# A change to a kernel

A Trainium2 kernel in raw Bass. Each change is traced through the code before it is run; then its result is given, and at the end why.

## The inputs

From the reference program:

~~~python
kernel_name = 'mk_gps_d2_gnn_r32_e562d3'
~~~

The reference program's inputs, by name, type and shape:

~~~text
x: float32 [625, 256]
src: int32 [20000]
dst: int32 [20000]
L0_gnn_W_l: float32 [256, 256]
L0_gnn_W_r: float32 [256, 256]
L0_gnn_att: float32 [4, 64]
L0_gnn_bias: float32 [256]
L0_gnn_gamma: float32 [256]
L0_gnn_beta: float32 [256]
L0_mix_ln1_g: float32 [256]
L0_mix_ln1_b: float32 [256]
L0_mix_Wx: float32 [256, 256]
L0_mix_bx: float32 [256]
L0_mix_Wq: float32 [32, 4]
L0_mix_Wk: float32 [32, 4]
L0_mix_Wv: float32 [32, 32]
L0_mix_Wo: float32 [256, 256]
L0_mix_bo: float32 [256]
L0_mix_ln2_g: float32 [256]
L0_mix_ln2_b: float32 [256]
L0_mix_W1: float32 [256, 1024]
L0_mix_b1: float32 [1024]
L0_mix_W2: float32 [1024, 256]
L0_mix_b2: float32 [256]
L0_ffn_gate_w: float32 [256, 16]
L0_ffn_gate_b: float32 [16]
L0_ffn_w1: float32 [16, 256, 512]
L0_ffn_w2: float32 [16, 256, 512]
L0_ffn_w3: float32 [16, 512, 256]
L1_gnn_Wq: float32 [256, 256]
L1_gnn_bq: float32 [256]
L1_gnn_Wk: float32 [256, 256]
L1_gnn_bk: float32 [256]
L1_gnn_Wv: float32 [256, 256]
L1_gnn_bv: float32 [256]
L1_gnn_Wskip: float32 [256, 256]
L1_gnn_bskip: float32 [256]
L1_gnn_Wgate: float32 [1, 768]
L1_gnn_bgate: float32 [1]
L1_gnn_ln_w: float32 [256]
L1_gnn_ln_b: float32 [256]
L1_gnn_prelu_a: float32 []
L1_mix_kln_weight: float32 [8, 1, 32]
L1_mix_kln_bias: float32 [8, 1, 32]
L1_mix_vln_weight: float32 [8, 1, 32]
L1_mix_vln_bias: float32 [8, 1, 32]
L1_ffn_ln1_w: float32 [256]
L1_ffn_ln2_w: float32 [256]
L1_ffn_wq: float32 [256, 256]
L1_ffn_wk: float32 [128, 256]
L1_ffn_wv: float32 [128, 256]
L1_ffn_wo: float32 [256, 256]
L1_ffn_router_w: float32 [8, 256]
L1_ffn_w1: float32 [8, 682, 256]
L1_ffn_w2: float32 [8, 256, 682]
L1_ffn_w3: float32 [8, 682, 256]
~~~

## The kernel

This version passes the check below. Parts that the changes do not touch are left out, as marked.

~~~python
from contextlib import ExitStack
import numpy as np
import concourse.bass as bass
from concourse import mybir
ALU = mybir.AluOpType
ACT = mybir.ActivationFunctionType
# ... lines 7 to 12 stand in the diff
N, D, E = 625, 256, 20000
P, T = 125, 5
K2 = D // 128
CHUNKS = [(0, 375, (0, 1, 2)), (375, 250, (3, 4))]
H = 4
HD = D // H
EC = E // P
G = 5
NG = EC // G
NBLK = 8
DH = D // NBLK
KR = 4
FF = 4 * D
NE0, HID0 = 16, 512
NE1, HID1 = 8, 682
BIG = 1e30
OH = N + 1
BANKS = 8
# ... lines 31 to 40 stand in the diff
V_GATEB = len(VECS[0]) * D
V_SIZE0 = V_GATEB + NE0
V_BGATE = len(VECS[1]) * D
V_PRELU = V_BGATE + 1
# ... lines 45 to 56 left out
SLOTS = 128
# ... lines 58 to 64 left out
def after(eng, sem, value):
    if not (isinstance(value, int) and value <= 0):
        eng.wait_ge(sem, value)
# ... lines 68 to 76 left out
def scores_written(which, g, j, b):
    if isinstance(g, int) and g < SINGLE:
        return 16 * (g * G + j) * (1 - which)
    odd = (b + j) % 2
    before = 16 * SINGLE * G * (1 - which) + 8 * (j - SINGLE * G + odd * (1 - 2 * which))
    return g * (8 * G) + before
class Chain:
    def __init__(self, eng, sem, base=0):
        self.eng, self.sem, self.base, self.n = eng, sem, base, 0
    def note(self, ins):
        self.n += 1
        return ins.then_inc(self.sem, 1)
    def fence(self):
        self.eng.wait_ge(self.sem, self.base + self.n)
    def link(self, ins):
# ... lines 92 to 98 stand in the diff
        sems = {}
        def sem(name):
            if name not in sems:
                sems[name] = ctx.enter_context(nc.semaphore(name))
            return sems[name]
        def sb(name, shape, dt=F32):
            return ctx.enter_context(nc.sbuf_tensor(name, shape, dt))
        xl_tab = nc.dram_tensor("xl_tab", [N, D], F32).ap()
        xr_tab = nc.dram_tensor("xr_tab", [N, D], F32).ap()
        row_tab = [nc.dram_tensor(f"row_tab{i}", [N, D], F32).ap() for i in range(2)]
        slot_y = nc.dram_tensor("slot_y", [NBLK0 * SLOTS, D], F32).ap()
        pair_scores = [nc.dram_tensor(f"pair_scores{i}", [N * N, H], F32).ap() for i in range(2)]
# ... lines 111 to 122 left out
        x, xn, ta, tb, tc, td, te = (sb(n, [P, T, D]) for n in ("x", "xn", "ta", "tb", "tc", "td", "te"))
        xlr = sb("xlr", [P, T, 2 * D])
        fa, fb_, fc, fd = (sb(n, [128, K2, N]) for n in ("fa", "fb", "fc", "fd"))
# ... lines 126 to 138 left out
        nblocks, first, upto = sb("nblocks", [P, NE0]), sb("first", [P, NE0]), sb("upto", [P, NE0])
# ... lines 140 to 142 left out
        nblocks_i, bown_i = sb("nblocks_i", [P, NE0], I32), sb("bown_i", [P, NBLK0], I32)
        slotf, sloti = sb("slotf", [P, 2, T]), sb("sloti", [P, 2, T], I32)
        before = sb("before", [P, P], BF16)
# ... lines 146 to 151 stand in the diff
        ids = sb("ids", [SLOTS, 2, 1], I32)
        gpart, gate = sb("gpart", [P, 3, T]), sb("gate", [P, T])
        rmx, rneg, rden, rrec = (sb(n, [P, T * H]) for n in ("rmx", "rneg", "rden", "rrec"))
        rmx_a = sb("rmx_a", [P, T * H])
        srci, dsti, celli = (sb(n, [P, EC], I32) for n in ("srci", "dsti", "celli"))
        srcf, dstf = (sb(n, [P, EC]) for n in ("srcf", "dstf"))
        cellf = tc[:, 0, 0:EC]
        idx_ring = sb("idx_ring", [P, 4, 3, G], I32)
# ... lines 160 to 170 stand in the diff
        assert at + FF // 128 * N <= ARENA
        sdense = arena[0:P, 0:4 * H * N].rearrange("p (s w n h) -> p s w n h", s=2, w=2, h=H)
        at = 4 * H * N
        masked, expd, prob, probT = (arena[0:P, at + i * 3 * N:at + (i + 1) * 3 * N].rearrange("p (s n) -> p s n", s=3)
                                     for i in range(4))
        assert at + 12 * N <= ARENA
        at = 0
        rope = arena[:, at:at + 2 * N].rearrange("p (w n) -> p w n", w=2)
        at += 2 * N
        fq = arena[:, at:at + 2 * K2 * N].rearrange("p (k w n) -> p k w n", k=K2, w=2)
        assert at + 2 * K2 * N <= 4 * H * N
        exw = arena[:, 0:2 * 4 * HID1].rearrange("p (s n) -> p s n", s=2)
# ... lines 183 to 201 left out
        banks = [ctx.enter_context(nc.psum_tensor(f"bank{b}", [128, 512], F32)) for b in range(BANKS)]
# ... lines 203 to 251 left out
        def _(pe):
# ... lines 253 to 266 left out
            def to_fm(name, src):
                for k in range(K2):
                    for c, (off, w, tiles) in enumerate(CHUNKS):
                        bank, done = group((name, k, c))
                        for t in tiles:
                            mm = pe.transpose(bank[:, t * P - off:t * P - off + P],
                                              src[:, t, k * 128:(k + 1) * 128], ident[0:P, 0:P])
                        mm.then_inc(done, 1)
            def linear_tm(name, f, rhs, width, ks=K2):
                for t in range(T):
                    bank, done = group((name, t))
                    for k in range(ks):
                        mm = pe.matmul(bank[0:P, 0:width], f[:, k, t * P:(t + 1) * P], rhs(k),
                                       start=(k == 0), stop=(k == ks - 1))
                    mm.then_inc(done, 1)
            def linear_fm(name, f, weights, m_tiles, ks=K2):
                for m in range(m_tiles):
                    for c, (off, w, _) in enumerate(CHUNKS):
                        bank, done = group((name, m, c))
                        for k in range(ks):
                            mm = pe.matmul(bank[:, 0:w], W(weights, k)[:, m * 128:(m + 1) * 128],
                                           f[:, k, off:off + w], start=(k == 0), stop=(k == ks - 1))
                        mm.then_inc(done, 1)
# ... lines 290 to 295 left out
            pe.wait_ge(sem("w0_in"), 16)
# ... lines 297 to 301 left out
            pe.wait_ge(sem("mixw_in"), 12 * 16)
            for t in range(T):
                bank, done = group(("qv", t))
                for k in range(K2):
                    mm = pe.matmul(bank[0:P, k * 144:k * 144 + 144], fc[:, k, t * P:(t + 1) * P],
                                   mixw[:, :, :].rearrange("p a b -> p (a b)"), start=True, stop=True)
                mm.then_inc(done, 1)
            for c, (off, w, _) in enumerate(CHUNKS):
                bank, done = group(("kT", c))
                for k in range(K2):
                    mm = pe.matmul(bank[0:32, 0:w], mixk[:, k, :], fc[:, k, off:off + w],
                                   start=(k == 0), stop=(k == 1))
                mm.then_inc(done, 1)
            pe.wait_ge(sem("ksoft"), 1)
            bank, done = group("kN")
            for t in range(T):
                mm = pe.transpose(bank[0:P, t * 32:t * 32 + 32], fd[0:32, 0, t * P:(t + 1) * P], ident[0:32, 0:32])
            mm.then_inc(done, 1)
            pe.wait_ge(sem("qsoft"), 1)
            for c, (off, w, tiles) in enumerate(CHUNKS):
                bank, done = group(("qT", c))
                for t in tiles:
                    mm = pe.transpose(bank[0:32, t * P - off:t * P - off + P], te[:, t, 0:32], ident[0:P, 0:P])
                mm.then_inc(done, 1)
# ... lines 326 to 328 left out
            for t in range(T):
                mm = pe.matmul(bank[0:32, 0:D], te[:, t, 32:64], td[:, t, :], start=(t == 0), stop=(t == T - 1))
            mm.then_inc(done, 1)
# ... lines 332 to 345 left out
            pe.wait_ge(sem("w2_in"), 16)
            linear_tm("m2", mlp, lambda k: w2[:, k, :], D, ks=FF // 128)
            REST = N - 512
            all_free()
            pe.wait_ge(sem("zero16"), 1)
            def zeros(first):
                for m in range(T):
                    pe.matmul(banks[m][0:P, 0:512], zero16[0:1, 0:P], zero16[0:1, 0:512], start=first, stop=not first,
                              skip_group_check=True)
                pe.matmul(banks[5][0:P, 0:4 * REST], zero16[0:1, 0:P], zero16[0:1, 0:4 * REST], start=first,
                          stop=not first, skip_group_check=True)
# ... lines 357 to 375 stand in the diff
                ring["n"] = 6
                def turn(i):
                    pe.wait_ge(sem(name + "_prob"), i + 1)
                    for c, off, w, tiles in chunks_upto(tiles_of(steps[i][0])):
                        bank, done = group((name, "pT", i, c))
                        for t in tiles:
                            mm = pe.transpose(bank[0:P, t * P - off:t * P - off + P],
                                              prob[:, i % 3, t * P:(t + 1) * P], ident[0:P, 0:P])
                        mm.then_inc(done, 1)
                def sum_v(i):
# ... lines 386 to 390 left out
                    for t in range(tiles_of(m)):
                        mm = pe.matmul(banks[b][0:P, h * 128:h * 128 + VW], probT[:, i % 3, t * P:(t + 1) * P],
                                       v_rows(t, h), start=(t == 0), stop=(t == tiles_of(m) - 1))
                    mm.then_inc(sem(name + "_sum"), 1)
# ... lines 395 to 408 left out
            def experts(name, nblk, units, w_in, w_out, n_out):
                nu = len(units)
                def row_nodes(b, s):
                    pe.wait_ge(sem(name + "_sel"), b + 1)
                    after(pe, sem(name + "_ids"), b)
                    for q in range(2 * T):
                        mm = pe.matmul(banks[7][:, 0:2], sel[:, s, q, :], node_id[:, q % T, :], start=(q == 0),
                                       stop=(q == 2 * T - 1))
                    mm.then_inc(sem(name + "_nodes"), 1)
                def turn_rows(b, s):
                    pe.wait_ge(sem(f"{name}_xs{s}"), (b - s) * 8 + 16)
                    after(pe, sem(name + "_xsT"), b)
                    for k in range(K2):
                        mm = pe.transpose(banks[0][:, k * 128:(k + 1) * 128], xs[:, s, k * 128:(k + 1) * 128],
                                          ident[:, :])
                    mm.then_inc(sem(name + "_turned"), 1)
                def hidden(b, s):
                    pe.wait_ge(sem(f"{name}_in{s}"), (b - s) * 8 + 16)
                    pe.wait_ge(sem(name + "_xsT"), b + 1)
                    for j, tiles in enumerate(units):
                        buf = j if nu == 2 else s
                        after(pe, sem(name + "_mul"), b * nu + (j - 1))
                        for q in range(2):
                            for i, (m, rows) in enumerate(tiles):
                                for k in range(K2):
                                    mm = pe.matmul(banks[1 + 2 * q + buf][0:rows, i * SLOTS:(i + 1) * SLOTS],
                                                   w_in(s, q, k, m, rows), xsT[:, s, k, :],
                                                   start=(k == 0), stop=(k == 1))
                        mm.then_inc(sem(name + "_hid"), 1)
                def output(b, s):
                    pe.wait_ge(sem(name + f"_wout{s}"), ((b - s) * 8 + 16) * n_out)
                    pe.wait_ge(sem(name + "_mul"), b * nu + nu)
                    after(pe, sem(name + "_ycopied"), b - 1)
                    flat = [x for tiles in units for x in tiles]
                    for m, rows in flat:
                        mm = pe.matmul(banks[5 + s][:, 0:D], hid[0:rows, s, m, :], w_out(s, m), start=(m == 0),
                                       stop=(m == len(flat) - 1))
                    mm.then_inc(sem(name + "_out"), 1)
# ... lines 447 to 477 left out
            pe.wait_ge(sem("w1_in"), 16)
# ... lines 479 to 493 left out
            for k in range(K2):
                bank, done = group(("ckv", k))
                for t in range(T):
                    mm = pe.matmul(bank[:, 0:128], td[:, t, k * 128:(k + 1) * 128], tc[:, t, k * 128:(k + 1) * 128],
                                   start=(t == 0), stop=(t == T - 1))
                mm.then_inc(done, 1)
            read_out(pe, "ckv")
            for t in range(T):
                bank, done = group(("cout", t))
                for k in range(K2):
                    mm = pe.matmul(bank[0:P, k * 128:(k + 1) * 128], fa[:, k, t * P:(t + 1) * P], ckv[:, k, :],
                                   start=True, stop=True)
                mm.then_inc(done, 1)
# ... lines 507 to 534 left out
        def _(dve):
            own = Chain(dve, sem("dve_own"))
# ... lines 537 to 548 left out
            def layernorm(src, dst, eps, done, stats_of=range(T)):
                for t in stats_of:
                    own.note(v.bn_stats(stats[:, t, :], src[:, t, :]))
                own.fence()
                for t in range(T):
                    own.note(v.bn_aggr(mv[:, t, :], stats[:, t, :]))
                own.fence()
                inverse_root(rstd[:, :], mv[:, :, 1], 1.0, eps)
                for t in range(T):
                    v.tensor_scalar(dst[:, t, :], src[:, t, :], mv[:, t, 0:1], rstd[:, t:t + 1], ALU.subtract,
                                    ALU.mult).then_inc(done[0], 1)
                dve.wait_ge(done[0], done[1])
            def affine(dst, layer, g, b, done):
                own.link(v.tensor_tensor(dst[:, :, :], dst[:, :, :], V(layer, g), ALU.mult))
                v.tensor_tensor(dst[:, :, :], dst[:, :, :], V(layer, b), ALU.add).then_inc(done, 1)
            def rmsnorm(src, dst, weight, junk, done):
# ... lines 565 to 569 left out
                for t in range(T):
                    ins = v.scalar_tensor_tensor(dst[:, t, :], src[:, t, :], rstd[:, t:t + 1], Vt(1, weight), ALU.mult,
                                                 ALU.mult)
                ins.then_inc(done, 1)
            def from_fm(name, dst):
                for c, (off, w, _) in enumerate(CHUNKS):
                    bank, freed = got(dve, (name, 1, c))
                    v.tensor_copy(dst[:, 1, off:off + w], bank[:, 0:w]).then_inc(freed, 1)
            def copy_indices(g, b):
                for w, a in enumerate((srci, dsti, celli)):
                    ins = v.tensor_copy(idx_ring[:, b % 4, w, :], a[:, bass.ds(g * G, G)])
# ... lines 581 to 590 stand in the diff
                if not (static and g < 2):
                    for w in range(1 if static and g - 1 <= SINGLE else 2):
                        after(dve, sem(f"scattered{w}"), scores_written(w, g - 1, 0, b - 1))
                v.tensor_reduce(sc_ring[:, s, :, :].rearrange("p g h -> p (g h)"),
                                zl.rearrange("p (a c) -> p a c", c=HD), AX.X, ALU.add).then_inc(sem("scored"), 1)
                if not (static and g + 2 >= NG):
                    copy_indices(g + 2, b + 2)
# ... lines 598 to 608 stand in the diff
                    score_group(g, g, early)
            v.memset(cnt[:, :, :], LOWEST).then_inc(sem("blank"), 1)
            v.memset(zero16[:, :], 0.0).then_inc(sem("zero16"), 1)
            own.note(v.memset(mixw[:, :, :], 0.0))
            v.memset(mixk[:, :, :], 0.0).then_inc(sem("mixw0"), 1)
            dve.wait_ge(sem("x_in"), 16)
            layernorm(x, xn, 1e-5, (sem("xn0"), T))
# ... lines 616 to 619 left out
            own.link(v.scalar_tensor_tensor(cellf[:, :], dstf[:, :], float(N), srcf[:, :], ALU.mult, ALU.add))
            own.link(v.tensor_copy(celli[:, :], cellf[:, :]))
            copy_indices(0, 0)
            copy_indices(1, 1)
            from_fm("xnT0", fa)
# ... lines 625 to 631 stand in the diff
            from_fm("mixhT", fb_)
            dve.wait_ge(sem("fb_in"), 16)
            for c, (off, w, _) in enumerate(CHUNKS):
                bank, freed = got(dve, ("xm", 1, c))
                v.tensor_scalar(fc[:, 1, off:off + w], bank[:, 0:w], fbias[:, FB_BX + 1:FB_BX + 2], None, ALU.add)\
                    .then_inc(freed, 1)
            for t in range(T):
                bank, freed = got(dve, ("qv", t))
                qv = bank[0:P, 0:288].rearrange("p (h c) -> p h c", h=NBLK)
                own.note(v.tensor_copy(te[:, t, 0:32].rearrange("p (h r) -> p h r", h=NBLK), qv[:, :, 0:KR]))
                v.tensor_copy(td[:, t, :].rearrange("p (h c) -> p h c", h=NBLK), qv[:, :, KR:KR + DH])\
# ... lines 643 to 657 left out
            v.tensor_tensor(q4, q4, spread(qst), ALU.subtract).then_inc(sem("qshift"), 1)
# ... lines 659 to 669 left out
            for c, (off, w, _) in enumerate(CHUNKS):
# ... lines 671 to 676 left out
            for c, (off, w, _) in enumerate(CHUNKS):
                bank, freed = got(dve, ("qkv", 1, c))
                v.tensor_copy(fb_[:, 1, off:off + w], bank[:, 0:w]).then_inc(freed, 1)
            for t in range(T):
                bank, freed = got(dve, ("attn", t))
# ... lines 682 to 688 stand in the diff
            score_early(3, 4)
            for t in range(T):
# ... lines 691 to 709 stand in the diff
                dve.wait_ge(sem(f"blank{w}"), T * 16)
            for m in range(T):
                own.note(v.tensor_copy(cnt[:, m, 0:512], banks[m][0:P, :]))
            own.note(v.tensor_copy(cnt[:, 0:4, 512:N], banks[5][0:P, 0:4 * REST].rearrange("p (m n) -> p m n", m=4)))
            v.tensor_copy(cnt[:, 4, 512:N], banks[6][0:P, 0:REST]).then_inc(sem("counts_out"), 1)
            own.fence()
            dve.wait_ge(sem("counts_out"), 1)
            own.link(v.tensor_scalar(nmask[:, :, :], cnt[:, :, :], 0.0, -BIG, ALU.is_equal, ALU.mult))
            def attend(name, take_scores, tiles_of, weigh, guard, dst, beside=None):
# ... lines 719 to 779 left out
            attend("l0", l0_take, all_tiles, True,
                   lambda o, a: v.tensor_scalar(o, a, 1e-16, None, ALU.add), te)
            own.link(v.tensor_tensor(te[:, :, :], te[:, :, :], V(0, "g_bias"), ALU.add))
            v.tensor_scalar(tc[:, :, :], te[:, :, :], 0.0, None, ALU.min).then_inc(sem("elu_min"), 1)
# ... lines 784 to 790 stand in the diff
            own.link(v.tensor_tensor(x[:, :, :], x[:, :, :], tb[:, :, :], ALU.add))
            def route(name, gate_name, ne, nblk, bias, eps):
                for t in range(T):
                    bank, freed = got(dve, (gate_name, t))
                    if bias is None:
                        ins = v.tensor_copy(lg[:, t, 0:ne], bank[0:P, 0:ne])
                    else:
                        ins = v.tensor_tensor(lg[:, t, 0:ne], bank[0:P, 0:ne], bias, ALU.add)
                    ins.then_inc(freed, 1)
# ... lines 800 to 858 left out
            def experts(name, nblk, units, then):
                nu = len(units)
                def select(b, s):
                    after(dve, sem(name + "_nodes"), b - 1)
                    after(dve, sem(name + "_shift"), b)
# ... lines 864 to 869 left out
                def node_ids(b, s):
                    dve.wait_ge(sem(name + "_nodes"), b + 1)
                    after(dve, sem(name + "_turned"), b - 1)
                    v.tensor_copy(ids[:, s, :], banks[7][:, 0:1]).then_inc(sem(name + "_ids"), 1)
                def step(b, s):
# ... lines 875 to 878 left out
                    after(dve, sem(name + "_out"), b - 1)
                    for j, tiles in enumerate(units):
                        buf = j if nu == 2 else s
                        dve.wait_ge(sem(name + "_silu"), b * nu + (j + 1))
                        for i0, m0, n, rows in runs(tiles):
                            ins = v.tensor_tensor(hid[0:rows, s, m0:m0 + n, :],
# ... lines 885 to 887 left out
                        ins.then_inc(sem(name + "_mul"), 1)
                    if not (isinstance(b, int) and b == 0):
                        copy_y(b - 1, 1 - s)
                def copy_y(b, s):
                    dve.wait_ge(sem(name + "_out"), b + 1)
                    if not (isinstance(b, int) and b < 2):
                        dve.wait_ge(sem(f"{name}_stored{s}"), (b - s) * 8)
                    v.tensor_copy(ys[:, s, :], banks[5 + s][:, 0:D]).then_inc(sem(name + "_ycopied"), 1)
                select(0, 0)
                select(1, 1)
                node_ids(0, 0)
                node_ids(1, 1)
                select(2, 0)
# ... lines 901 to 907 stand in the diff
                        dve.wait_ge(sem(name + "_added"), 2 * t + j + 1)
                    if then is not None:
                        then(t)
            layernorm(x, xn, 1e-5, (sem("xn1"), T))
# ... lines 912 to 914 left out
            layernorm(x, xn, 1e-5, (sem("xn2"), T), stats_of=())
            from_fm("xnT2", fa)
            for c, (off, w, _) in enumerate(CHUNKS):
                bank, freed = got(dve, ("gq", 1, c))
                for rows, to in halves(1, off, w):
                    ins = v.tensor_scalar(to, bank[rows, 0:w], fbias[rows, FB_BQ + 1:FB_BQ + 2], None, ALU.add)
                ins.then_inc(freed, 1)
# ... lines 922 to 925 left out
            dve.wait_ge(sem("vec1_in"), 16)
# ... lines 927 to 939 left out
            def beside_l1(i):
# ... lines 941 to 964 left out
                elif i == 14:
                    v.tensor_tensor(td[:, :, :], td[:, :, :], V(1, "kln_b"), ALU.add).then_inc(sem("cmix"), 1)
# ... lines 967 to 970 left out
            attend("l1", from_banks("l1", lambda m, off, w: nmask[:, m, off:off + w], HD ** -0.5, all_tiles),
                   all_tiles, True, lambda o, a: v.tensor_scalar(o, a, 1e-30, None, ALU.max), te, beside_l1)
# ... lines 973 to 975 left out
            for k in range(K2):
                bank, freed = got(dve, ("ckv", k))
                v.scalar_tensor_tensor(ckv[:, k, :], bank[:, 0:128], 1.0 / N, block32[:, :], ALU.mult, ALU.mult)\
                    .then_inc(freed, 1)
            dve.wait_ge(sem("gated"), 1)
            for t in range(T):
# ... lines 982 to 988 stand in the diff
                v.tensor_tensor(x[:, t, :], bank[0:P, 0:D], x[:, t, :], ALU.add).then_inc(freed, 1)
            dve.wait_ge(sem("g1"), 1)
            own.link(v.tensor_scalar(te[:, :, :], ta[:, :, :], 0.0, vec[:, V_PRELU:V_PRELU + 1], ALU.min, ALU.mult))
            own.link(v.scalar_tensor_tensor(ta[:, :, :], ta[:, :, :], 0.0, te[:, :, :], ALU.max, ALU.add))
            read_out(dve, "cout")
            own.link(v.tensor_tensor(x[:, :, :], x[:, :, :], ta[:, :, :], ALU.add))
            layernorm(x, xn, 1e-5, (sem("xn3"), T))
            rmsnorm(xn, ta, "rms1", tb, sem("ah"))
            from_fm("ahT", fa)
            dve.wait_ge(sem("rope_in"), 16)
            for name, f in (("aq", fb_), ("ak", fc)):
# ... lines 1000 to 1014 left out
            for t in range(T):
                bank, freed = got(dve, ("av", t))
                v.tensor_copy(td[:, t, 0:128], bank[0:P, 0:128]).then_inc(freed, 1)
# ... lines 1018 to 1021 left out
            for t in range(T):
                bank, freed = got(dve, ("ao", t))
                v.tensor_tensor(tb[:, t, :], bank[0:P, 0:D], xn[:, t, :], ALU.add).then_inc(freed, 1)
            read_out(dve, "ao")
            rmsnorm(tb, ta, "rms2", td, sem("flat"))
# ... lines 1027 to 1031 left out
        def _(act):
            a = nc.scalar
            def from_fm(name, dst):
                for c, (off, w, _) in enumerate(CHUNKS):
                    bank, freed = got(act, (name, 0, c))
                    a.activation(dst[:, 0, off:off + w], bank[:, 0:w], ACT.Copy).then_inc(freed, 1)
# ... lines 1038 to 1045 left out
            act.wait_ge(sem("fb_in"), 16)
# ... lines 1047 to 1051 left out
            a.activation(te[:, :, 0:32], te[:, :, 0:32], ACT.Exp).then_inc(sem("qexp"), 1)
# ... lines 1053 to 1085 left out
            def experts(name, nblk, units):
                nu = len(units)
                def copy_turned(b, s):
                    act.wait_ge(sem(name + "_turned"), b + 1)
                    after(act, sem(name + "_hid"), (b - 1) * nu)
# ... lines 1091 to 1096 left out
                def step(b, s):
                    static = isinstance(b, int)
                    if not (static and b + 1 >= nblk):
                        copy_turned(b + 1, 1 - s)
                    for j, tiles in enumerate(units):
                        buf = j if nu == 2 else s
                        act.wait_ge(sem(name + "_hid"), b * nu + (j + 1))
                        after(act, sem(name + "_mul"), b * nu + (j - 1))
                        for i0, m0, n, rows in runs(tiles):
                            ins = a.activation(silu[0:rows, buf, i0:i0 + n, :],
                                               banks[1 + buf][0:rows, i0 * SLOTS:(i0 + n) * SLOTS]
                                               .rearrange("p (m n) -> p m n", n=SLOTS), ACT.Silu)
                        ins.then_inc(sem(name + "_silu"), 1)
# ... lines 1110 to 1122 left out
            for c, (off, w, _) in enumerate(CHUNKS):
                bank, freed = got(act, ("gq", 0, c))
                for rows, to in halves(0, off, w):
                    ins = a.activation(to, bank[rows, 0:w], ACT.Identity, bias=fbias[rows, FB_BQ:FB_BQ + 1])
                ins.then_inc(freed, 1)
# ... lines 1128 to 1139 left out
        def _(pool):
            p = nc.gpsimd
            own = Chain(pool, sem("pool_own"))
# ... lines 1143 to 1145 left out
            own.note(p.memset(block32[:, :], 0.0))
            own.fence()
            p.affine_select(out=ident[:, :], in_=ident[:, :], compare_op=ALU.not_equal, fill=1.0, base=0,
# ... lines 1149 to 1154 stand in the diff
                   allow_small_or_imprecise_dtypes=True).then_inc(sem("iotas"), 1)
            p.iota(iota_e[:, :], pattern=[[1, NE0]], base=0, channel_multiplier=0,
                   allow_small_or_imprecise_dtypes=True).then_inc(sem("iotas"), 1)
            own.note(p.affine_select(out=lower[:, :], in_=lower[:, :], compare_op=ALU.is_ge, fill=-BIG,
                                     base=(T - 1) * P, pattern=[[-1, N]], channel_multiplier=1))
            b4 = block4[:, :].rearrange("p (b c) -> p b c", b=NBLK)
            own.link(p.affine_select(out=b4, in_=b4, compare_op=ALU.is_ge, fill=0.0, base=0,
                                     pattern=[[-KR, NBLK], [0, DH]], channel_multiplier=1))
            own.link(p.affine_select(out=b4, in_=b4, compare_op=ALU.is_ge, fill=0.0, base=KR - 1,
                                     pattern=[[KR, NBLK], [0, DH]], channel_multiplier=-1))
# ... lines 1165 to 1167 left out
            own.note(p.affine_select(out=before[:, :], in_=before[:, :], compare_op=ALU.is_gt, fill=0.0, base=0,
                                     pattern=[[1, P]], channel_multiplier=-1))
            own.note(p.affine_select(out=before_e[:, :, :], in_=before_e[:, :, :], compare_op=ALU.is_gt, fill=0.0,
                                     base=0, pattern=[[1, NE0], [-1, NE0]], channel_multiplier=0))
            own.note(p.memset(ones16[:, :], 1.0))
            own.note(p.iota(iota_b[:, :], pattern=[[1, NBLK0]], base=0, channel_multiplier=0,
                            allow_small_or_imprecise_dtypes=True))
            own.fence()
            for q in range(4):
# ... lines 1177 to 1187 stand in the diff
                after(pool, sem(f"scattered{which}"), scores_written(which, g, j, b))
                pool.sem_inc(sem("pool_turn"), 1)
                p.indirect_dma_start(
                    out=pair_scores[which], in_=sc_ring[:, b % 2, j, :], in_offset=None,
                    out_offset=bass.IndirectOffsetOnAxis(ap=idx_ring[:, b % 4, 2, j:j + 1], axis=0))\
                    .then_inc(sem(f"scattered{which}"), 16)
            def turn(g, b):
# ... lines 1195 to 1197 left out
                for j in range(G):
# ... lines 1199 to 1218 left out
            for w in range(2):
                pool.wait_ge(sem(f"scattered{w}"), scores_written(w, NG, 0, NG))
            def choices(name, tab, nblk):
                def gather_rows(b, s):
                    pool.wait_ge(sem(name + "_ids"), b + 1)
                    after(pool, sem(name + "_turned"), b - 1)
                    pool.sem_inc(sem("pool_turn"), 1)
                    p.indirect_dma_start(out=xs[:, s, :], out_offset=None, in_=tab,
                                         in_offset=bass.IndirectOffsetOnAxis(ap=ids[:, s, :], axis=0))\
# ... lines 1228 to 1230 left out
                for s in range(2):
                    pool.wait_ge(sem(f"{name}_stored{s}"), 16 * ((nblk + 1 - s) // 2))
                for t in range(T):
# ... lines 1234 to 1240 stand in the diff
                p.memset(fq[(1 - q) * HD:(2 - q) * HD, :, q, :], 0.0).then_inc(sem("fq_zeros"), 1)
            choices("e1", row_tab[1], NBLK1)
        @block.sync
        def _(sp):
            sp.dma_start(x[:, :, :], x_in.rearrange("(t p) d -> p t d", p=P)).then_inc(sem("x_in"), 16)
            n_lr = WOFF["lr"][1]
            sp.dma_start(wres[:, :, 0:n_lr], w0_in[:, :, 0:n_lr]).then_inc(sem("wlr_in"), 16)
            sp.dma_start(srci[:, :], src_in).then_inc(sem("edges_in"), 16)
            sp.dma_start(dsti[:, :], dst_in).then_inc(sem("edges_in"), 16)
            sp.dma_start(vec[:, 0:V_SIZE0], vec0_in.partition_broadcast(P)).then_inc(sem("vec0_in"), 16)
            sp.dma_start(fbias[:, :], fb_in).then_inc(sem("fb_in"), 16)
            sp.dma_start(wres[:, :, n_lr:W_SIZES[0]], w0_in[:, :, n_lr:]).then_inc(sem("w0_in"), 16)
            sp.wait_ge(sem("mixw0"), 1)
            for q in range(4):
                rows = slice(32 * q, 32 * q + 32)
                sp.dma_start(mixw[rows, q, :], mixw_in[:, 0:KR + DH]).then_inc(sem("mixw_in"), 16)
                for k in range(K2):
                    at = (4 * k + q) * KR
                    sp.dma_start(mixk[rows, k, at:at + KR], mixw_in[:, KR + DH:]).then_inc(sem("mixw_in"), 16)
            cells = [t.rearrange("(m p n) h -> m p (n h)", m=T, p=P) for t in pair_scores]
            def blank_cells(w, tiles):
                for m in tiles:
                    sp.dma_start(cells[w][m], cnt[:, 0:4, :].rearrange("p m n -> p (m n)"))\
                        .then_inc(sem(f"blank{w}"), 16)
            sp.wait_ge(sem("blank"), 1)
            blank_cells(0, range(3))
            read_out(sp, "lr")
            for w, tab in enumerate((xl_tab, xr_tab)):
                sp.dma_start(tab.rearrange("(t p) d -> p t d", p=P), xlr[:, :, w * D:(w + 1) * D])\
                    .then_inc(sem("tables"), 16)
            blank_cells(0, range(3, T))
# ... lines 1272 to 1277 stand in the diff
            for m in range(T):
                if m >= 2:
                    sp.wait_ge(sem("l0_taken"), (m - 1) * H)
                for w in range(2):
                    sp.dma_start(sdense[:, m % 2, w, :, :].rearrange("p n h -> p (n h)"), cells[w][m])\
                        .then_inc(sem(f"sdense{m % 2}"), 16)
            def expert_weights(name, nblk, nu, w_in, w_outs):
                def owned(b, *weights):
                    owner = sp.value_load(bown_i[0:1, bass.ds(b, 1)], min_val=0, max_val=w_in.shape[0] - 1)
                    return [w[bass.ds(owner, 1)].rearrange("e p n -> (e p) n") for w in weights]
                def load_out(b, s):
                    parts = owned(b, *w_outs)
                    after(sp, sem(name + "_out"), b - 1)
# ... lines 1291 to 1293 left out
                def load(b, s):
                    w, = owned(b, w_in)
                    after(sp, sem(name + "_hid"), (b - 1) * nu)
                    sp.dma_start(exw[:, s, 0:w.shape[1]], w).then_inc(sem(f"{name}_in{s}"), 16)
                    if not (isinstance(b, int) and b == 0):
                        load_out(b - 1, 1 - s)
                sp.wait_ge(sem(name + "_owners"), 1)
                block_steps(sp, nblk, load)
                load_out(nblk - 1, (nblk - 1) % 2)
            def store_rows(name, tab, src):
                sp.dma_start(tab.rearrange("(t p) d -> p t d", p=P), src[:, :, :]).then_inc(sem(name + "_tab"), 16)
            sp.wait_ge(sem("xn1"), T)
            store_rows("e0", row_tab[0], xn)
            expert_weights("e0", NBLK0, 1, exp0_in, [exp0o_in])
            sp.wait_ge(sem("e0_slots"), 1)
            sp.dma_start(wres[:, :, 0:W_SIZES[1]], w1_in).then_inc(sem("w1_in"), 16)
            sp.dma_start(vec[:, 0:V_SIZE], vec1_in.partition_broadcast(P)).then_inc(sem("vec1_in"), 16)
            sp.wait_ge(sem("e0_added"), 2 * T)
            sp.dma_start(rope, rope_in).then_inc(sem("rope_in"), 16)
            read_out(sp, "l2", "agg")
            sp.wait_ge(sem("flat"), 1)
            store_rows("e1", row_tab[1], ta)
            expert_weights("e1", NBLK1, 2, exp1_in, [exp1o_in, exp1r_in])
            for t in range(T):
                sp.wait_ge(sem("e1_added"), 2 * t + 2)
                sp.dma_start(out[t * P:(t + 1) * P, :], x[:, t, :]).then_inc(sem("out"), 16)
            sp.wait_ge(sem("out"), T * 16)
def kernel(**inputs):
# ... lines 1322 to 1327 left out
    def columns(v):
# ... lines 1329 to 1344 left out
    def expert(win, wgate, wout, rows):
        n_exp, _, hidden = win.shape
        w_in = np.concatenate([w.reshape(n_exp, K2, 128, hidden).transpose(0, 2, 1, 3).reshape(n_exp, 128, -1)
                               for w in (win, wgate)], axis=2)
        main = hidden // rows * rows
        w_out = wout[:, :main].reshape(n_exp, -1, rows, D).transpose(0, 2, 1, 3).reshape(n_exp, rows, -1)
        return w_in, w_out, wout[:, main:]
    exp0, exp0o, _ = expert(a["L0_ffn_w1"], a["L0_ffn_w2"], a["L0_ffn_w3"], HT0)
    exp1, exp1o, exp1r = expert(a["L1_ffn_w1"].transpose(0, 2, 1), a["L1_ffn_w3"].transpose(0, 2, 1),
                                a["L1_ffn_w2"].transpose(0, 2, 1), HT1)
    arrays = {
# ... lines 1356 to 1361 stand in the diff
        "w0": halves(a["L0_gnn_W_l"], a["L0_gnn_W_r"], a["L0_mix_Wx"], a["L0_mix_Wo"], a["L0_mix_W1"],
                     a["L0_ffn_gate_w"]),
        "w1": halves(a["L1_gnn_Wq"].T, a["L1_gnn_Wk"].T, a["L1_gnn_Wv"].T, a["L1_gnn_Wskip"].T, wq, wq[:, other],
                     wk2, wk2[:, other], a["L1_ffn_wv"].T, a["L1_ffn_wo"].T, a["L1_ffn_router_w"].T),
        "w2": a["L0_mix_W2"].reshape(FF // 128, 128, D).transpose(1, 0, 2),
# ... lines 1367 to 1376 left out
    for name, v in arrays.items():
        v = np.ascontiguousarray(v)
        in_map[f"in_{name}"] = v
        args.append(nc.dram_tensor(f"in_{name}", v.shape, mybir.dt.from_np(v.dtype), kind="ExternalInput").ap())
    args.append(nc.dram_tensor("out_x", (N, D), F32, kind="ExternalOutput").ap())
    build(nc, *args)
    return run_bass_kernel_spmd(nc, [in_map], core_ids=[0]).results[0]["out_x"]
~~~

## The check

Each version is built for the chip and then run in the instruction-level simulator with its race detector on. The run must end, and the outputs must be finite and agree with the reference within bounds. A version can fail by a data race, a semaphore race, a deadlock, NaN or inf, wrong values, a read of memory that it has not written, or a refusal by the build. The simulator fills memory that was never written with NaN and refuses most reads of bytes that still belong to an earlier tile.

## Change 1, to the kernel above

~~~diff
--- before.py
+++ after.py
@@ -7,6 +7,7 @@
 AX = mybir.AxisListType
 F32 = mybir.dt.float32
 BF16 = mybir.dt.bfloat16
+F32R = mybir.dt.float32r
 FP16 = mybir.dt.float16
 I32 = mybir.dt.int32
 U32 = mybir.dt.uint32
@@ -31,10 +32,10 @@
 SINGLE = 10
 LOWEST = -3e38
 VW = 96
-EARLY = 8
-PACED = (NG - 8) // 8
+EARLY, LATE = 8, SINGLE + 2
 EDGE_LINKS = 3
-assert NG % 8 == 0 and EARLY % 4 == 0 and EARLY + 4 + 4 * PACED <= NG - 2
+ROUNDS = [(0, 2), (2, 2), (4, 1)]
+assert (NG - LATE) % 4 == 0 and LATE % 4 == 0 and NG - LATE > 8
 VECS = [["att", "g_bias", "g_gamma", "g_beta", "ln1_g", "ln1_b", "bo", "ln2_g", "ln2_b", "b2"],
         ["bv", "bskip", "wg_skip", "wg_rst", "wg_diff", "ln_w", "ln_b", "kln_w", "kln_b", "vln_w", "vln_b",
          "rms1", "rms2"]]
@@ -92,7 +93,7 @@
         self.note(ins)
         self.fence()
 ARENA = 18436
-def build(nc, x_in, src_in, dst_in, vec0_in, vec1_in, fb_in, w0_in, w1_in, w2_in, mixw_in, exp0_in, exp0o_in,
+def build(nc, x_in, src_in, dst_in, dst_cols_in, vec0_in, vec1_in, fb_in, w0_in, w1_in, w2_in, mixw_in, exp0_in, exp0o_in,
           exp1_in, exp1o_in, exp1r_in, rope_in, out):
     ctx = ExitStack()
     with ctx:
@@ -146,6 +147,7 @@
         ones16 = sb("ones16", [P, P], BF16)
         before_e = sb("before_e", [P, NE0, NE0])
         iota_b = sb("iota_b", [P, NBLK0])
+        node_f = sb("node_f", [P, T])
         iota_s = sb("iota_s", [P, SLOTS], FP16)
         node_id = sb("node_id", [P, T, 2], FP16)
         slot_rel = sb("slot_rel", [P, 2 * T])
@@ -160,11 +162,21 @@
         sc_ring = sb("sc_ring", [P, 2, G, H])
         cnt = sb("cnt", [P, T, N])
         nmask = sb("nmask", [P, T, N], BF16)
-        arena = sb("arena", [128, ARENA])
+        with nc.sbuf_tensor("arena", [128, ARENA], F32) as arena:
+            pass
+        late_pads = [sb("late_pad0", [128, G * D])]
+        late_hi = sb("late_hi", [128, T, D], F32R)
+        late_pads.append(sb("late_pad1", [128, G * D]))
+        late_lo = sb("late_lo", [128, T, D], F32R)
+        late_pads.append(sb("late_pad2", [128, 2 * G * OH]))
+        late_ohT = sb("late_ohT", [128, 2, T, G * P], F32R)
         gat = arena[0:P, 0:4 * G * D].rearrange("p (s w c) -> p s w c", s=2, w=2)
         at = 4 * G * D
         oh = arena[0:P, at:at + 2 * G * OH].bitcast(BF16).rearrange("p (s w g n) -> p s w g n", s=2, w=2, g=G)
         at += 2 * G * OH
+        ohT, xr_hi, xr_lo = late_ohT[0:P], late_hi[0:P], late_lo[0:P]
+        dst_row = fc[0:P, :, :].rearrange("p k n -> p (k n)").bitcast(I32).rearrange("p (s n) -> p s n", s=2)
+        xr_parts = [xr_hi, xr_lo]
         w2 = arena[:, at:at + FF // 128 * D].rearrange("p (k n) -> p k n", n=D)
         at += FF // 128 * D
         mlp = arena[:, at:at + FF // 128 * N].rearrange("p (k n) -> p k n", n=N)
@@ -357,19 +369,42 @@
                 return pe.matmul(banks[6][0:P, 0:REST], zero16[0:1, 0:P], zero16[0:1, 0:REST], start=first,
                                  stop=not first, skip_group_check=True)
             zeros(True)
-            with pe.Fori(0, NG // 4) as i:
+            def count(s, columns):
+                for j in columns:
+                    for m in range(T):
+                        lhsT = oh[:, s, 1, j, m * P:(m + 1) * P]
+                        pe.matmul(banks[m][0:P, 0:512], lhsT, oh[:, s, 0, j, 0:512], start=False, stop=False,
+                                  skip_group_check=True)
+                        rest = banks[5][0:P, m * REST:(m + 1) * REST] if m < 4 else banks[6][0:P, 0:REST]
+                        mm = pe.matmul(rest, lhsT, oh[:, s, 0, j, 512:N], start=False, stop=False,
+                                       skip_group_check=True)
+                return mm
+            with pe.Fori(0, LATE // 4) as i:
                 for b in range(4):
-                    s = b % 2
                     pe.wait_ge(sem("onehot"), i * 4 + (b + 1))
-                    for j in range(G):
-                        for m in range(T):
-                            lhsT = oh[:, s, 1, j, m * P:(m + 1) * P]
-                            pe.matmul(banks[m][0:P, 0:512], lhsT, oh[:, s, 0, j, 0:512], start=False, stop=False,
-                                      skip_group_check=True)
-                            rest = banks[5][0:P, m * REST:(m + 1) * REST] if m < 4 else banks[6][0:P, 0:REST]
-                            mm = pe.matmul(rest, lhsT, oh[:, s, 0, j, 512:N], start=False, stop=False,
-                                           skip_group_check=True)
-                    mm.then_inc(sem("onehot_used"), 1)
+                    count(b % 2, range(G)).then_inc(sem("onehot_used"), 1)
+            def late_group(g, b):
+                s = b % 2
+                pe.wait_ge(sem("onehotT"), g - (LATE - 1))
+                for r, (first, n) in enumerate(ROUNDS):
+                    after(pe, sem("xr_read"), g * len(ROUNDS) + (r - LATE * len(ROUNDS)))
+                    for j in range(n):
+                        for part in range(2):
+                            for t in range(T):
+                                mm = pe.matmul(banks[7][0:P, j * D:(j + 1) * D],
+                                               ohT[:, s, t, (first + j) * P:(first + j + 1) * P],
+                                               xr_parts[part][:, t, :], start=(part == 0 and t == 0),
+                                               stop=(part == 1 and t == T - 1))
+                    mm.then_inc(sem("xr_made"), 1)
+                    if r == 0:
+                        pe.wait_ge(sem("onehot"), g + 1)
+                    mm = count(s, range(first, first + n))
+                mm.then_inc(sem("onehot_used"), 1)
+            for b in range(4):
+                late_group(LATE + b, b)
+            with pe.Fori(LATE // 4 + 1, NG // 4) as i:
+                for b in range(4):
+                    late_group(i * 4 + b, b)
             zeros(False).then_inc(sem("counted"), 1)
             pe.wait_ge(sem("counts_out"), 1)
             def attend(name, scores, v_rows, tiles_of):
@@ -581,10 +616,14 @@
                 ins.then_inc(sem("indices"), 1)
             def score_group(g, b, ch):
                 s = b % 2
-                static = isinstance(g, int)
                 dve.wait_ge(sem(f"gathered{s}"), (g - s) * (G * 16) + 2 * G * 16)
                 zl, zr = gat[:, s, 0, :], gat[:, s, 1, :]
                 ch.link(v.tensor_tensor(zl, zl, zr, ALU.add))
+                finish_scores(g, b, ch, zr)
+            def finish_scores(g, b, ch, zr):
+                s = b % 2
+                static = isinstance(g, int)
+                zl = gat[:, s, 0, :]
                 ch.link(v.scalar_tensor_tensor(zr, zl, 0.2, zl, ALU.mult, ALU.max))
                 ch.link(v.tensor_tensor(zl.rearrange("p (g c) -> p g c", g=G), zr.rearrange("p (g c) -> p g c", g=G),
                                         Vt(0, "att").unsqueeze(1).to_broadcast([P, G, D]), ALU.mult))
@@ -598,11 +637,38 @@
             def onehots(g, b):
                 s = b % 2
                 after(dve, sem("onehot_used"), g - 1)
-                for j in range(G):
+                onehot_columns(g, s, range(G)).then_inc(sem("onehot"), 1)
+            def onehot_columns(g, s, columns):
+                for j in columns:
                     for w, a in enumerate((srcf, dstf)):
                         ins = v.tensor_scalar(oh[:, s, w, j, :], iota_n[:, :], a[:, bass.ds(g * G + j, 1)], None,
                                               ALU.is_equal)
-                ins.then_inc(sem("onehot"), 1)
+                return ins
+            def onehots_by_node(g, b):
+                s = b % 2
+                dve.wait_ge(sem(f"dst_row{s}"), g * 8 + (16 - 8 * (LATE + s)))
+                after(dve, sem("xr_made"), g * len(ROUNDS) - len(ROUNDS) * (LATE + 1))
+                for t in range(T):
+                    ins = v.tensor_scalar(ohT[:, s, t, :], dst_row[:, s, :], node_f[:, t:t + 1], None, ALU.is_equal)
+                ins.then_inc(sem("onehotT"), 1)
+            def late_group(g, b, ch):
+                s = b % 2
+                more = not (isinstance(g, int) and g + 1 >= NG)
+                if more:
+                    onehots_by_node(g + 1, b + 1)
+                dve.wait_ge(sem(f"late{s}"), g * (8 * G) + (16 * G - 8 * G * (LATE + s)))
+                for r, (first, n) in enumerate(ROUNDS):
+                    dve.wait_ge(sem("xr_made"), g * len(ROUNDS) + (r + 1 - LATE * len(ROUNDS)))
+                    zl = gat[:, s, 0, first * D:(first + n) * D]
+                    v.tensor_tensor(zl, zl, banks[7][0:P, 0:n * D], ALU.add).then_inc(sem("xr_read"), 1)
+                    if more:
+                        if r == 0:
+                            dve.wait_ge(sem("onehot_used"), g)
+                        ins = onehot_columns(g + 1, 1 - s, range(first, first + n))
+                if more:
+                    ins.then_inc(sem("onehot"), 1)
+                dve.wait_ge(sem("xr_read"), g * len(ROUNDS) + (1 - LATE) * len(ROUNDS))
+                finish_scores(g, b, ch, tc[:, :, :].rearrange("p t d -> p (t d)"))
             early = Chain(dve, sem("edge_own"))
             def score_early(*groups):
                 for g in groups:
@@ -625,7 +691,7 @@
             for t in range(T):
                 bank, freed = got(dve, ("lr", t))
                 v.tensor_copy(xlr[:, t, :], bank[0:P, :]).then_inc(freed, 1)
-            layernorm(xn, ta, 1e-5, (sem("ln1"), T))
+            layernorm(xn, ta, 1e-5, (sem("ln"), T))
             dve.wait_ge(sem("vec0_in"), 16)
             affine(ta, 0, "ln1_g", "ln1_b", sem("mixh"))
             own.note(v.tensor_tensor(tb[:, :, :], xn[:, :, :], V(0, "bo"), ALU.add))
@@ -682,7 +748,7 @@
                 v.tensor_tensor(tb[:, t, :], bank[0:P, 0:D], tb[:, t, :], ALU.add).then_inc(freed, 1)
             read_out(dve, "attn")
             score_early(2)
-            layernorm(tb, ta, 1e-5, (sem("ln2"), T))
+            layernorm(tb, ta, 1e-5, (sem("ln"), 2 * T))
             affine(ta, 0, "ln2_g", "ln2_b", sem("h2"))
             own.link(v.tensor_tensor(tb[:, :, :], tb[:, :, :], V(0, "b2"), ALU.add))
             from_fm("h2T", fb_)
@@ -691,19 +757,32 @@
                 bank, freed = got(dve, ("m2", t))
                 v.tensor_tensor(tb[:, t, :], bank[0:P, 0:D], tb[:, t, :], ALU.add).then_inc(freed, 1)
             read_out(dve, "m2")
-            score_early(*range(5, EARLY))
-            def scores_and_onehots(z, n, o, per, ch):
-                for b in range(n):
-                    score_group(z + b, b, ch)
-                    for c in range(per):
-                        onehots(o + (b * per + c), c % 2)
-            dve.wait_ge(sem("iotas"), 4)
-            scores_and_onehots(EARLY, 4, 0, 2, early)
-            with dve.Fori(0, PACED) as i:
-                scores_and_onehots(i * 4 + (EARLY + 4), 4, i * 8 + 8, 2,
-                                   Chain(dve, sem("edge_own"), i * (4 * EDGE_LINKS) + (EARLY + 4) * EDGE_LINKS))
-            for z in range(EARLY + 4 + 4 * PACED, NG):
-                score_group(z, z, Chain(dve, sem("edge_own"), z * EDGE_LINKS))
+            dve.wait_ge(sem("iotas"), 5)
+            for g in range(5, EARLY):
+                score_early(g)
+                onehots(g - 5, (g - 5) % 2)
+            onehots(3, 1)
+            for g in range(EARLY, LATE):
+                score_early(g)
+                for o in range(2):
+                    onehots((g - EARLY) * 2 + 4 + o, o)
+            xr = xlr[:, :, D:2 * D]
+            own.link(v.tensor_copy(xr_hi, xr))
+            own.link(v.tensor_tensor(xr_lo, xr, xr_hi.bitcast(F32), ALU.subtract))
+            onehots(LATE, 0)
+            onehots_by_node(LATE, 0)
+            late0 = LATE * EDGE_LINKS
+            per = EDGE_LINKS - 1
+            ch = Chain(dve, sem("edge_own"), late0)
+            for b in range(4):
+                late_group(LATE + b, b, ch)
+            with dve.Fori(LATE // 4 + 1, NG // 4 - 1) as i:
+                ch = Chain(dve, sem("edge_own"), i * (4 * per) + (late0 - LATE * per))
+                for b in range(4):
+                    late_group(i * 4 + b, b, ch)
+            ch = Chain(dve, sem("edge_own"), late0 + (NG - 4 - LATE) * per)
+            for b in range(4):
+                late_group(NG - 4 + b, b, ch)
             REST = N - 512
             dve.wait_ge(sem("counted"), 1)
             for w in range(2):
@@ -784,7 +863,7 @@
             dve.wait_ge(sem("elu_exp"), 1)
             own.link(v.scalar_tensor_tensor(te[:, :, :], te[:, :, :], 0.0, tc[:, :, :], ALU.max, ALU.add))
             own.link(v.scalar_tensor_tensor(te[:, :, :], te[:, :, :], -1.0, xn[:, :, :], ALU.add, ALU.add))
-            layernorm(te, ta, 1e-5, (sem("ln_g0"), T))
+            layernorm(te, ta, 1e-5, (sem("ln"), 3 * T))
             affine(ta, 0, "g_gamma", "g_beta", sem("g0"))
             dve.wait_ge(sem("g0"), 1)
             own.link(v.tensor_tensor(x[:, :, :], x[:, :, :], ta[:, :, :], ALU.add))
@@ -901,7 +980,7 @@
                 block_steps(dve, nblk, step)
                 copy_y(nblk - 1, (nblk - 1) % 2)
                 for t in range(T):
-                    dve.wait_ge(sem(f"{name}_back{t}"), 2 * 16)
+                    dve.wait_ge(sem(f"back{t}"), 2 * 16 * (1 + int(name[1])))
                     for j in range(2):
                         v.scalar_tensor_tensor(x[:, t, :], yg[:, j, t, :], wtop[:, t, j:j + 1], x[:, t, :],
                                                ALU.mult, ALU.add).then_inc(sem(name + "_added"), 1)
@@ -982,7 +1061,7 @@
                 own.note(v.scalar_tensor_tensor(te[:, t, :], ta[:, t, :], gate[:, t:t + 1], te[:, t, :], ALU.mult,
                                                 ALU.add))
             own.fence()
-            layernorm(te, ta, 1e-5, (sem("ln_g1"), T))
+            layernorm(te, ta, 1e-5, (sem("ln"), 4 * T))
             affine(ta, 1, "ln_w", "ln_b", sem("g1"))
             for t in range(T):
                 bank, freed = got(dve, ("cout", t))
@@ -1149,6 +1228,8 @@
                             pattern=[[-1, 128]], channel_multiplier=1).then_inc(sem("ident"), 2)
             p.iota(iota_n[:, :], pattern=[[1, OH]], base=0, channel_multiplier=0,
                    allow_small_or_imprecise_dtypes=True).then_inc(sem("iotas"), 1)
+            p.iota(node_f[:, :], pattern=[[P, T]], base=0, channel_multiplier=1,
+                   allow_small_or_imprecise_dtypes=True).then_inc(sem("iotas"), 1)
             p.iota(iota_s[:, :], pattern=[[1, SLOTS]], base=0, channel_multiplier=0,
                    allow_small_or_imprecise_dtypes=True).then_inc(sem("iotas"), 1)
             p.iota(node_id[:, :, :], pattern=[[P, T], [0, 2]], base=0, channel_multiplier=1,
@@ -1177,11 +1258,12 @@
                 ins = p.memset(block32[32 * q:32 * q + 32, 32 * q:32 * q + 32], 1.0)
             ins.then_inc(sem("blocks"), 1)
             def gather(g, b, j):
-                for w, tab in enumerate((xl_tab, xr_tab)):
+                late = not isinstance(g, int) or g >= LATE
+                for w, tab in enumerate((xl_tab,) if late else (xl_tab, xr_tab)):
                     p.indirect_dma_start(
                         out=gat[:, b % 2, w, j * D:(j + 1) * D], out_offset=None, in_=tab,
                         in_offset=bass.IndirectOffsetOnAxis(ap=idx_ring[:, b % 4, w, j:j + 1], axis=0))\
-                        .then_inc(sem(f"gathered{b % 2}"), 16)
+                        .then_inc(sem(f"late{b % 2}" if late else f"gathered{b % 2}"), 16)
             def scatter(g, b, j):
                 static = isinstance(g, int)
                 which = 0 if static and g < SINGLE else (b + j) % 2
@@ -1234,7 +1316,7 @@
                     for j in range(2):
                         p.indirect_dma_start(out=yg[:, j, t, :], out_offset=None, in_=slot_y,
                                              in_offset=bass.IndirectOffsetOnAxis(ap=sloti[:, j, t:t + 1], axis=0))\
-                            .then_inc(sem(f"{name}_back{t}"), 16)
+                            .then_inc(sem(f"back{t}"), 16)
             choices("e0", row_tab[0], NBLK0)
             pool.wait_ge(sem("e0_added"), 2 * T)
             for q in range(2):
@@ -1272,6 +1354,16 @@
             sp.dma_start(w2, w2_in).then_inc(sem("w2_in"), 16)
             sp.wait_ge(sem("h2"), 1)
             blank_cells(1, range(T))
+            rows = dst_cols_in.rearrange("(g c) p -> g (c p)", c=G)
+            def dst_rows(g, s):
+                after(sp, sem("onehotT"), g - (LATE + 1))
+                sp.dma_start(dst_row[:, s, :], rows[bass.ds(g, 1), :].rearrange("a n -> (a n)").partition_broadcast(P))\
+                    .then_inc(sem(f"dst_row{s}"), 16)
+            dst_rows(LATE, 0)
+            dst_rows(LATE + 1, 1)
+            with sp.Fori(LATE // 2 + 1, NG // 2) as i:
+                for s in range(2):
+                    dst_rows(i * 2 + s, s)
             for w in range(2):
                 sp.wait_ge(sem(f"scattered{w}"), scores_written(w, NG, 0, NG))
             sp.wait_ge(sem("counts_out"), 1)
@@ -1356,6 +1448,7 @@
         "x": a["x"],
         "src": a["src"].reshape(P, EC),
         "dst": a["dst"].reshape(P, EC),
+        "dst_cols": a["dst"].reshape(P, EC).T,
         "vec0": np.concatenate([v.reshape(-1) for v in l0]),
         "vec1": np.concatenate([v.reshape(-1) for v in l1]),
         "fb": np.concatenate([columns(a[n]) for n in ("L0_mix_bx", "L0_mix_b1", "L1_gnn_bq", "L1_gnn_bk")], axis=1),
~~~

### Trace

1. Hunks in order.
- F32R name; LATE=12, ROUNDS, PACED removed.
- `dst_cols_in` argument; `node_f`.
- `arena` is allocated and released, then pads, `late_hi`, `late_lo` and `late_ohT` are placed; `dst_row` is a view of `fc`.
- PE: `count`, `late_group`, bank 7, semaphores `onehotT`, `xr_read`, `xr_made`.
- DVE: `finish_scores`, `onehot_columns`, `onehots_by_node`, `late_group`, `ln` shared by four layernorms, new main loop, `back{t}`.
- Pool: a fifth iota on `iotas` (`node_f`), `gather` onto `late{s}`.
- SP: `dst_rows` DMAs; host array `dst_cols`.

2. Constants. EC=160, NG=32, LATE=12. The asserts give 20%4=0, 12%4=0 and 20>8, so all hold. The `arrays` order x, src, dst, dst_cols, vec0 matches the signature.

3. Does the overlay land where intended? In floats, `gat` blocks are [s0,w0] 0..1280, [s0,w1] 1280..2560, [s1,w0] 2560..3840 and [s1,w1] 3840..5120. `late_hi` sits at 1280..2560 and `late_lo` at 3840..5120, exactly the two w=1 blocks. The 6260-float pad covers `oh` (5120..11380). `late_ohT` needs 2*5*625=6250, so 11380..17630, or four floats later under 32-byte rounding. It never touches `oh`. It covers `w2` and most of `mlp` (13428..18428).

4. The new tensors end below the old arena's 18436. Anything allocated after them would share the tail of `mlp`. The arena lines that are printed are views; lines 183 to 201 are left out, so this stays open and cannot be counted as a fault.

5. Are the `mlp`/`w2` bytes dead when `ohT` is written? `onehots_by_node(LATE, 0)` comes after `read_out(dve, "m2")`, and those banks were made by the matmuls that read `mlp` and `w2`. The blocks w=1 were last used by groups 10 and 11. Each link of `finish_scores` waits for completion, and the final reduce reads `zl` only. The writes of `xr_hi` and `xr_lo` come after both groups.

6. Do late gathers spare w=1? `enumerate((xl_tab,) if late ...)` writes w=0 only. A register g counts as late. Pool's calling loop is in omitted lines. The printed lines do not prove that the turns for groups below LATE are static.
The wait for `late{s}`: g=12 gives 480+80-480=80, five gathers of 16; g=13 gives 80; g=14 gives 160; g=31, s=1 gives 1240+80-520=800, ten groups. The counts agree. `gathered0` at g=10 is 960, six groups of 160.

7. `dst_row` bytes. `fc[0:P]` holds 1250 floats, which is two slots of 625. Column j*P+p of `rows[g]` is dst[p, 5g+j], matching `ohT` columns `(first + j) * P`. `node_f` = 125t + partition is the node number. Can SP overwrite an `fc` still being read? SP has waited `h2`; DVE reached it after reading the `attn` banks, which PE made after the qv and kT matmuls that read `fc`. h2T goes to `fb_`. No printed layer 0 read follows.

8. SP to DVE counts. g=12 and 13 need no wait and raise `dst_row0` and `dst_row1` to 16. g=14 waits `onehotT` ≥ 1 (group 12 read slot 0), g=31 waits 18 (group 29 done). DVE waits: g=12 gives 16, g=13 gives 16, g=14 gives 32, g=31 gives 248+16-104=160, ten loads. Each slot has its own semaphore and only one load in flight, as the Trainium skill's DMA page asks.

9. One-hot production. `onehots` makes 0,1,2, then 3, then 4..11, then 12: thirteen increments, with parity equal to the slot. Group 2 waits `onehot_used` ≥ 1; group 12 waits 11, so group 10 has left slot 0. PE's Fori over 0..2 counts groups 0..11.

10. PE and DVE handshake, group 12. PE waits `onehotT` ≥ 1, r=0 skips `xr_read`, fills bank 7, `xr_made`=1, then needs `onehot` ≥ 13, already there. DVE issues `onehots_by_node(13)`, waits `late0` 80 and `xr_made` 1, adds, then waits `onehot_used` ≥ 12, reached after group 11. It writes slot 1 of `oh`. PE r=1 waits `xr_read` 1, r=2 waits 2, then `onehot_used`=13. DVE raises `onehot` to 14.
Group 13: `onehots_by_node(14)` waits `xr_made` ≥ 3 and `dst_row0` 32; PE waits `onehotT` 2 and `xr_read` 3. DVE then needs `onehot_used` 13. None of these waits points back at itself.
Middle, g=20: PE waits `xr_read` ≥ 24, eight groups of three; DVE waits `xr_made` 25 and `onehot_used` 20. Last, g=31: `more` is false, PE waits `onehotT` 20 and `onehot` 32, both supplied during group 30. No cycle appears.

11. Does the second start in bank 7 spoil the first? j=1 clears written-bits of the whole bank, as the Trainium skill's PSUM page says, but j=0 has already received all ten matmuls, and its data stays. The next round starts only after `xr_read`, so DVE and PE are apart on bank 7. `count` works in banks 0 to 6, whose bits are untouched by bank 7's clears. `all_free()` precedes the first use.

12. Operands. lhsT is [125,125] and rhs [125,256], both F32R; output 512 fp32 at most, one bank. DVE reads one PSUM and one SBUF input. `tensor_copy` rounds into `xr_hi`, and the remainder goes to `xr_lo` through `bitcast(F32)`, so their sum keeps precision. Whether F32R objects to 125 stationary columns, the Trainium skill does not say; it is a residual risk.

13. Chains. Early groups use three links: 12*3=36. Late groups use two. Static 12..15 end at 44; the Fori base at i=4 is 32+12=44; the tail base is 36+16*2=68, and i=6 ends at 60+8=68. The adds are covered by the wait `xr_read` ≥ 3(g-11), which is 3 at g=12. Scratch is now `tc`; `cellf` was consumed into `celli`, and the next printed use is `elu_min`, a full write. Any other uses of `tc` between those would be in omitted lines.

14. Score waits. At g=12, w=0, `scores_written(0, 11, 0, -1)` is 440+408=848, that is 800 plus 3*16 from group 10. With the w=1 wait of the same loop, that frees the `sc_ring` slot for group 12 and index slot 2 for group 14.

15. Merged semaphores. `ln` waits T, 2T, 3T, 4T match increments on one engine, in order. `back{t}` waits 32, then 64; Pool issues e1 only after `e0_added`. Seven names are added and eight vanish, so the total does not grow. `iotas` reaches 5 with `node_f`. `late0` the Python number does not clash with the semaphore string.

16. After the loops, `sdense` overwrites `gat` and `xr` bytes. SP waits `counts_out`, which follows `counted`, hence every late matmul and every DVE add.

17. Weighing: no fault was established. The riskiest new access is PE reading `late_hi`, `late_lo` and `late_ohT` over recycled arena bytes; it is closed by `pe.wait_ge(sem("onehotT"), g - (LATE - 1))`, since DVE fences the `xr` copies before that increment. Residual risks are an unseen allocation under the arena tail, Pool's hidden loop, and F32R rules. The forecast is a pass.

Verdict before the run: it passes the check (chance of passing: 77 in 100).

### Result

The version passed the check.

## Why change 1 passed

A near version failed with a data race:

~~~text
RaceCondition: Single-core race (core 0)
WRITE(late_hi) without proper synchronization with prior op WRITE(arena) that updates gathered0 to 512, but this WRITE only waited on gathered0 >= 480. The prior op is SDMA packets on SWDGE queue 0 (qPoolDynamic) engines 5,6,7,8,9 (#81 on engine 0).
Prior Instruction I-7869 :  PL DMACopy out=[dt.float32@arena_set+1280:[[18436, 125], [1, 256]]] in=[dt.float32@xr_tab_set:[[256, 625], [1, 256]], dt.int32@idx_ring_set+35:[[60, 125], [1, 1]], R[Pool_last_index_7867]] queue=qPoolDynamic mode=Copy oob_is_err=True cce_op=AluOpType.bypass single_packet=False ant_dge_precooked=False  update:S[gathered0]+=16
[cut]
~~~

From that version to this one:

~~~diff
--- before.py
+++ after.py
@@ -620,9 +620,9 @@
                 zl, zr = gat[:, s, 0, :], gat[:, s, 1, :]
                 ch.link(v.tensor_tensor(zl, zl, zr, ALU.add))
-                finish_scores(g, b, ch)
-            def finish_scores(g, b, ch):
+                finish_scores(g, b, ch, zr)
+            def finish_scores(g, b, ch, zr):
                 s = b % 2
                 static = isinstance(g, int)
-                zl, zr = gat[:, s, 0, :], gat[:, s, 1, :]
+                zl = gat[:, s, 0, :]
                 ch.link(v.scalar_tensor_tensor(zr, zl, 0.2, zl, ALU.mult, ALU.max))
                 ch.link(v.tensor_tensor(zl.rearrange("p (g c) -> p g c", g=G), zr.rearrange("p (g c) -> p g c", g=G),
@@ -669,5 +669,5 @@
                     ins.then_inc(sem("onehot"), 1)
                 dve.wait_ge(sem("xr_read"), g * len(ROUNDS) + (1 - LATE) * len(ROUNDS))
-                finish_scores(g, b, ch)
+                finish_scores(g, b, ch, tc[:, :, :].rearrange("p t d -> p (t d)"))
             early = Chain(dve, sem("edge_own"))
             def score_early(*groups):
@@ -758,7 +758,4 @@
                 v.tensor_tensor(tb[:, t, :], bank[0:P, 0:D], tb[:, t, :], ALU.add).then_inc(freed, 1)
             read_out(dve, "m2")
-            xr = xlr[:, :, D:2 * D]
-            own.link(v.tensor_copy(xr_parts[0], xr))
-            v.tensor_tensor(xr_parts[1], xr, td[:, :, :], ALU.subtract)
             dve.wait_ge(sem("iotas"), 5)
             for g in range(5, EARLY):
@@ -770,4 +767,7 @@
                 for o in range(2):
                     onehots((g - EARLY) * 2 + 4 + o, o)
+            xr = xlr[:, :, D:2 * D]
+            own.link(v.tensor_copy(xr_hi, xr))
+            own.link(v.tensor_tensor(xr_lo, xr, xr_hi.bitcast(F32), ALU.subtract))
             onehots(LATE, 0)
             onehots_by_node(LATE, 0)
~~~

The easiest place to break is the reuse of bytes: `late_hi` and `late_lo` lie on `gat[:, 0, 1, :]` and `gat[:, 1, 1, :]`, which the Pool gathers from `xr_tab` still fill for groups 0 to 11.

The near version wrote `xr_parts[0]` right after `read_out(dve, "m2")`, before groups 5 to 11 were scored. DVE had then waited only for `gathered0 >= 480`, three groups of 160 (0, 2, 4). I-7869 updates to 512, the second gather of group 6. It writes `arena_set+1280`, and `idx_ring_set+35` is slot 2, w=1, j=0.

Here the two writes stand after the loop that calls `score_early(g)` up to `LATE`. Group 10 waits `gathered0 >= 960` and group 11 waits `gathered1 >= 960`, six whole groups on each. Later gathers take only `(xl_tab,) if late`, so none lands in w=1. `own.link` completes each copy before `onehots_by_node(LATE, 0)` raises `onehotT`, on which PE waits.

The deciding rule comes from the message and the DMA skill page: as far as a DMA goes, its bytes are safe to overwrite after a wait for its full completion count, one that no other DMA in flight on that semaphore can fill, and the near version's wait for 480 falls short even of 512. The moved subtraction also takes `xr_hi.bitcast(F32)` in place of `td`; what `td` would have given is not run.

The trace in hindsight. The forecast was right. Steps 5 and 6 decided it: the writes follow groups 10 and 11, "`gathered0` at g=10 is 960", and late gathers touch w=0 only.

Step 15 is false: "Seven names are added and eight vanish". Thirteen are added (`late` 2, `dst_row` 2, `onehotT`, `xr_made`, `xr_read`, `ln`, `back` 5) and fourteen vanish (four layernorm names, ten `_back`).

Steps 4, 6 and 13 rested on left-out lines, and step 12 left F32R rules open. The pass settles for the build and the simulator the arena tail, the Pool loop, other uses of `tc` and the 125-column F32R operand; for the chip it settles none.

To carry over. When a change lays new tensors over a buffer that DMAs still fill, find the last DMA into those bytes and check that the first new write stands after a wait for that DMA's full semaphore count, one that no other DMA in flight on that semaphore can fill.
